# A change to a kernel

A Trainium2 kernel in raw Bass. Each change is traced through the code before it is run; then its result is given, and at the end why.

## The inputs

From the reference program:

~~~python
kernel_name = 'mk_early_fusion_d1_tok_img768_r4_377022'
~~~

The reference program's inputs, by name, type and shape:

~~~text
x: float32 [32, 3, 64, 64]
txt: float32 [32, 32, 192]
L0_tok_gamma: float32 [3840]
L0_tok_beta: float32 [3840]
L0_tok_W: float32 [3840, 192]
L0_tok_b: float32 [192]
L0_attn_w_qkv: float32 [192, 576]
L0_attn_w_proj: float32 [192, 192]
L0_attn_b_proj: float32 [192]
L0_attn_temperature: float32 [12, 1, 1]
L0_ffn_b2: float32 [192]
L0_ffn_W1: int32 [768, 192]
L0_ffn_b1: int32 [768]
L0_ffn_W2: int32 [192, 768]
L0_ffn_gelu_lut: int32 [64]
~~~

## The kernel

This version passes the check below. Parts that the changes do not touch are left out, as marked.

~~~python
from contextlib import ExitStack
import concourse.bass as bass
from concourse import mybir
ALU = mybir.AluOpType
ACT = mybir.ActivationFunctionType
AX = mybir.AxisListType
F32 = mybir.dt.float32
BF16 = mybir.dt.bfloat16
I32 = mybir.dt.int32
ds = bass.ds
P = 128
NB = 32
NTOK = 48
NPATCH = 4
E = 192
EC = 96
C2 = E // EC
T = NTOK // 4
TT = NPATCH
NROW = NB * NTOK
PIX = 16
WIN = PIX + 2
CH = 3
ROWS = CH * WIN
KC = 2 * ROWS
NCH = WIN // 2
NWIN = WIN * ROWS
CF = 6
PATCH_DIM = PIX * PIX * 15
SHIFTS = ((0, 0), (0, -1), (0, 1), (-1, 0), (1, 0))
NS = len(SHIFTS)
ORDER = (0, 1, 2, 3, 4)
HEADS = 12
D = 16
PAIRS = HEADS // 2
KPAD = 64
SCALE = D ** -0.5
NI = NB // 2
EPS = 1e-5
F = 768
FC = F // P
SIGN = (1, 3, 5)
LUT = 64
GT = 4
NG = T // GT
NORM_ACT = 3
NGT = GT * P
MAGIC = 1.5 * 2.0 ** 23
S_IN = 0.02
M1 = 0.02 * 0.01 / 0.05
S_OUT = 0.01 * 0.01
LUT_SHIFT = 118
ZP_G = 120.0
SLOT_OF = (0, 2, 1)
W1_BANKS, W2_BANKS = (2, 4, 5), (5, 6, 7)
Y_BANKS = (0, 1, 3, 7, 0, 1)
HID_BANKS = (4, 5, 6, 0, 1)
B_QK, B_S, B_V, B_X, B_PT, B_O = 0, 1, 3, 4, 5, 7
def later(i, n):
    return not isinstance(i, int) or i >= n
def exists(i):
    return not isinstance(i, int) or 0 <= i < NI
def placement(s, par):
    oy, ox = SHIFTS[s]
    first = 1 + ox
    dx = first + (par - first) % 2
    return dx - first, (dx - par) // 2, par * ROWS + 1 + oy
def build(nc, x, txt, gamma, beta, w_tok, b_tok, w_qkv, w_proj, b_proj, temp, b2, w1, b1, w2, lut, out):
    with ExitStack() as ctx:
        def sb(name, shape, dt=F32):
            return ctx.enter_context(nc.sbuf_tensor(name, shape, dt))
        def sem(name):
            return ctx.enter_context(nc.semaphore(name))
        ps = ctx.enter_context(nc.psum_tensor("ps", [P, 8, 512], F32))
        psb = ps.bitcast(BF16) if hasattr(ps, "bitcast") else ps[:, :, :].bitcast(BF16)
        ident = sb("ident", [P, P])
# ... lines 77 to 107 left out
        hn = sb("hn", [P, T, E])
# ... lines 109 to 111 left out
        hnt = sb("hnt", [EC, C2, NB * KPAD])
        wqkv = sb("wqkv", [EC, C2, 3 * E])
# ... lines 114 to 116 left out
        qs = sb("qs", [P, 2, 3, 2 * KPAD])
        vb = sb("vb", [P, 2, PAIRS, 2, 2, D])
        kc = wa_mem[:, 3000:3000 + 2 * 3 * NTOK].rearrange("p (b s k) -> p b s k", b=2, s=3)
# ... lines 120 to 190 left out
        brow_ready = sem("brow_ready")
        we_ready = sem("we_ready")
        tok_ps = sem("tok_ps")
        h_ready = sem("h_ready")
# ... lines 195 to 197 left out
        hnt_ready = sem("hnt_ready")
# ... lines 199 to 202 left out
        proj_ps, q_ready, kc_ready, k_ready, v_ready = (
            sem(n) for n in ("proj_ps", "q_ready", "kc_ready", "k_ready", "v_ready"))
        scores_ps, masked, max_ready, shifted, probs_ready = (
            sem(n) for n in ("scores_ps", "masked", "max_ready", "shifted", "probs_ready"))
# ... lines 207 to 212 left out
        y_ps, h2_ready, ln2v, ln2s, qb_ready, h2_bias = (
            sem(n) for n in ("y_ps", "h2_ready", "ln2v", "ln2s", "qb_ready", "h2_bias"))
# ... lines 215 to 221 left out
        def window(t):
            lo, hi = max(0, PIX * t - 1), min(64, PIX * t + PIX + 1)
            return xs_rows[:, :, lo:hi], lo - (PIX * t - 1), hi - lo
        def of_window(tile, d0, n):
            return tile.rearrange("p (x r) -> p r x", x=WIN)[:, :, d0:d0 + n]
        count_flat = count[:, :, :, :].rearrange("p x c y -> p (x c y)")
        hnt_tok = hnt[:, :, :].rearrange("p c (b n) -> p c b n", n=KPAD)[:, :, :, 0:NTOK].rearrange(
            "p c b (t q) -> p c t b q", q=4)
# ... lines 230 to 233 left out
        def squares(t):
            return ps[:, 4 + 2 * (t % 2):6 + 2 * (t % 2), :].rearrange("p b k -> p (b k)")[:, 0:NWIN]
        def xt_copy(eng, copy, t, done):
            for c0 in range(0, NCH, 3):
                j = 3 * t + c0 // 3
                eng.wait_ge(xt_ps, j + 1)
                copy(xt[:, t, c0:c0 + 3, :], ps[0:KC, j % 3, 0:3 * P].rearrange("p (c k) -> p c k", c=3)).then_inc(done, 1)
        def place_weights(eng, s):
            eng.wait_ge(wa_zero[s], 1)
            for par in range(2):
                px, ch, at = placement(s, par)
                for c in range(CH):
                    p0 = at + WIN * c
                    eng.dma_start(wa[p0:p0 + PIX, s, ch:ch + 8, :],
                                  w_rows[:, px:PIX:2, s * CH + c, :]).then_inc(w_in[s], 16)
        def hnt_copy(act, t, n):
            act.wait_ge(hnt_ps, n + 1)
            nc.scalar.copy(hnt_tok[:, :, t], ps[0:EC, n % 2, 0:2 * P].rearrange("p (c b q) -> p c b q", c=2, q=4)).then_inc(hnt_ready, 1)
        def layernorm_stats(tiles, then):
            for t in tiles:
                ins = nc.vector.bn_stats(stats[:, t, :], h[:, t])
            then(ins)
            for t in tiles:
                ins = nc.vector.bn_aggr(mv[:, t, :], stats[:, t, :])
            then(ins)
        def normalize(t):
            nc.vector.tensor_scalar(hn[:, t], h[:, t], mv[:, t, 0:1], rstd[:, t:t + 1],
                                    ALU.subtract, ALU.mult).then_inc(hn_ready, 1)
        def turn(pe, t, n):
            pe.wait_ge(hn_ready, (t - TT if t >= TT else T - TT + t) + 1)
            if n >= 2:
                pe.wait_ge(hnt_ready, n - 1)
            for c in range(C2):
                last = nc.tensor.transpose(ps[0:EC, n % 2, c * P:(c + 1) * P], hn[:, t, c * EC:(c + 1) * EC], ident[:, :])
            last.then_inc(hnt_ps, 1)
        block = ctx.enter_context(nc.Block())
        @block.sync
        def _(sp):
            sp.wait_ge(gb_zero, 1)
            sp.dma_start(gb[0:PIX, 0], gamma.rearrange("(y k) -> y k", y=PIX)).then_inc(gb_in, 16)
# ... lines 274 to 276 left out
                lo, hi = max(0, PIX * q - 1), min(64, PIX * q + PIX + 1)
                r0 = lo - (PIX * q - 1)
                sp.dma_start(xs_mem[q:P:NPATCH, :].rearrange("p (c r) -> p c r", c=CH)[:, :, r0 * 64:(r0 + hi - lo) * 64],
                             x[:, :, lo:hi, :].rearrange("b c r x -> b c (r x)")).then_inc(x_in, 16)
            for n, s in enumerate(ORDER):
                place_weights(sp, s)
                if n == 1:
                    sp.dma_start(h[:, TT:T, :], txt.rearrange("b (q t) e -> (b q) t e", t=T - TT)).then_inc(txt_in, 16)
            sp.dma_start(btok[:, :], b_tok.unsqueeze(0)).then_inc(btok_in, 16)
            for a, b, at in ((0, E, 0), (E + P, 2 * E, E), (E, E + P, 2 * P), (2 * E, 3 * E, 2 * E)):
                sp.dma_start(wqkv[:, :, at:at + b - a],
                             w_qkv.rearrange("(c p) n -> p c n", p=EC)[:, :, a:b]).then_inc(wqkv_in, 16)
            sp.dma_start(tempb[:, :], temp.rearrange("h a b -> (a b h)").partition_broadcast(P)).then_inc(temp_in, 16)
            sp.dma_start(bp[:, :], b_proj.partition_broadcast(P)).then_inc(bp_in, 16)
            sp.dma_start(wp[:, :, :], w_proj.rearrange("(c p) n -> p c n", p=EC)).then_inc(wp_in, 16)
            sp.dma_start(lutb[:, :], lut.partition_broadcast(P)).then_inc(lut_in, 16)
            sp.dma_start(b1i[:, :], b1.rearrange("(p i) -> p i", i=FC)).then_inc(b1_in, 16)
            sp.dma_start(w1i[:, :, :], w1.rearrange("(p i) e -> p i e", i=FC)).then_inc(w1_in, 16)
            sp.dma_start(b2b[:, :], b2.partition_broadcast(P)).then_inc(b2_in, 16)
            sp.dma_start(w2i[:, :, :], w2.rearrange("(c p) n -> p c n", p=EC)).then_inc(w2_in, 16)
            for gi in range(NG):
                if gi < NG - 1:
# ... lines 299 to 307 left out
        def _(pool):
            nstep = [0]
            def then(ins):
                nstep[0] += 1
                ins.then_inc(pool_step, 1)
                pool.wait_ge(pool_step, nstep[0])
# ... lines 314 to 347 left out
            for n in range(1, NS):
                pool.wait_ge(wg_ready, n + 1)
                gp.tensor_tensor(we[:, CF:], we[:, CF:], wg[:, n % 2], ALU.add).then_inc(we_pool, 1)
                pool.wait_ge(we_pool, n)
            pool.wait_ge(temp_in, 16)
            then(gp.tensor_tensor(dmask[:, :, :], eye[:, :].unsqueeze(1).broadcast_to([P, HEADS, NTOK]),
                                  tempb[:, :].unsqueeze(2).broadcast_to([P, HEADS, NTOK]), ALU.mult))
            gp.tensor_scalar(dmask[:, :, :], dmask[:, :, :], -1.0, 1.0, ALU.mult, ALU.add).then_inc(dmask_ready, 1)
            pool.wait_ge(bp_in, 16)
            pool.wait_ge(hn_ready, T - TT)
            def add_bias(lo, hi):
                gp.tensor_tensor(h[:, lo:hi], h[:, lo:hi], bp[:, :].unsqueeze(1).broadcast_to([P, hi - lo, E]),
                                 ALU.add).then_inc(h_bias, 1)
            add_bias(TT, T)
            def shift(i, buf):
                pool.wait_ge(max_ready, i + 1)
                gp.tensor_tensor(sm[:, buf], sm[:, buf],
                                 mx[:, buf].unsqueeze(2).broadcast_to([P, HEADS, NTOK]),
                                 ALU.subtract).then_inc(shifted, 1)
            def divide(i, buf):
                pool.wait_ge(rs_ready, i + 1)
                gp.tensor_tensor(pr[:, buf, :, 0:NTOK], pr[:, buf, :, 0:NTOK],
                                 rs[:, buf].unsqueeze(2).broadcast_to([P, HEADS, NTOK]),
                                 ALU.mult).then_inc(divided, 1)
            def own_keys(i, buf):
                pool.wait_ge(kc_ready, 4 * (i + 1))
                if later(i, 2):
                    pool.wait_ge(scores_ps, i - 1)
                gp.tensor_tensor(ks[:, buf], kc[:, buf].unsqueeze(2).broadcast_to([P, 3, 4, NTOK]),
                                 own_head[:, :].unsqueeze(1).unsqueeze(3).broadcast_to([P, 3, 4, NTOK]),
                                 ALU.mult).then_inc(k_ready, 1)
            def step(i, buf):
                if exists(i):
                    shift(i, buf)
                if exists(i - 1):
                    divide(i - 1, 1 - buf)
                if exists(i + 2):
                    own_keys(i + 2, buf)
# ... lines 386 to 396 left out
            def add_constant(gi):
                pool.wait_ge(qn_ready, NORM_ACT * (gi + 1))
                pool.wait_ge(qn_dve, (GT - NORM_ACT) * (gi + 1))
                r = slice(GT * gi, GT * gi + GT)
                gp.tensor_tensor(h[:, r], h[:, r], cb[:, :].unsqueeze(1).broadcast_to([P, GT, E]),
                                 ALU.add).then_inc(h2_bias, 1)
                pool.wait_ge(h2_bias, gi + 1)
            def add_residual(gi):
                for k in range(2):
                    pool.wait_ge(yo_scaled, 2 * gi + k + 1)
                    r = slice(GT * gi + 2 * k, GT * gi + 2 * k + 2)
                    gp.tensor_tensor(yo[:, r], yo[:, r], h[:, r], ALU.add).then_inc(y_ready, 1)
# ... lines 409 to 414 left out
        def _(act):
# ... lines 416 to 422 left out
            def square(t):
                act.wait_ge(centred, 2 * (t + 1))
                if t >= 2:
                    act.wait_ge(sq_summed, t - 1)
                a.square(squares(t), xc[:, t]).then_inc(sq_ready, 1)
            def centre(t):
                src, d0, n = window(t)
                act.wait_ge(mean_ready, t + 1)
                ins = a.activation(of_window(xc[:, t], d0, n), src, ACT.Identity, bias=mean_t[:, t:t + 1])
                if d0 > 0 or n < WIN:
                    col = 0 if d0 > 0 else WIN - 1
                    ins.then_inc(centred, 1)
                    a.activation(xc[:, t, col * ROWS:col * ROWS + ROWS], zcol[:, :], ACT.Identity,
                                 bias=mean_t[:, t:t + 1]).then_inc(centred, 1)
                else:
                    ins.then_inc(centred, 2)
# ... lines 439 to 448 left out
            def times_gamma(n, s):
                act.wait_ge(w_in[s], 16 * 6)
                if n >= 3:
                    act.wait_ge(we_pool, n - 2)
                for k in range(NCH - CF):
                    dst = we[:, CF + k] if n == 0 else wg[:, n % 2, k]
                    ins = a.activation(dst, wa[:, s, CF + k], ACT.Copy, scale=gbp[:, 0, s, CF + k:CF + k + 1])
                ins.then_inc(wg_ready, 1)
# ... lines 457 to 473 left out
            def w_copy(n, banks):
                act.wait_ge(wt_ps, n + 1)
                if n < FC:
                    a.copy(w1t[:, :, n, :], psb[0:EC, banks[n % 3], 0:2 * P].rearrange("p (c k) -> p c k", c=2)).then_inc(wt_ready, 1)
                else:
                    a.mul(w2t[:, n - FC, :], psb[:, banks[n % 3], 0:E], 0.5 if n - FC in SIGN else 1.0).then_inc(wt_ready, 1)
            for u in range(2):
                act.wait_ge(lnv_ready, 2 + u)
                a.sqrt(rstd[:, 2 * u:2 * u + 2], rstd[:, 2 * u:2 * u + 2]).then_inc(lns_ready, 1)
                if u == 0:
                    for t in range(TT + 4, T):
                        hnt_copy(act, t, t - TT)
                    act.wait_ge(w2_in, 16)
                    a.copy(w2b[:, :, :], w2i[:, :, :]).then_inc(w_cast, 1)
                    hnt_copy(act, 0, T - TT)
                    hnt_copy(act, 1, T - TT + 1)
                    for n in range(FC):
                        w_copy(n, W1_BANKS)
            act.wait_ge(lns_ready, 3)
            a.activation(warm[:, :], rstd[:, 0:1], ACT.Exp).then_inc(exp_table, 1)
            hnt_copy(act, 2, T - TT + 2)
            hnt_copy(act, 3, T - TT + 3)
            def q_copy(i, buf, bank=B_QK):
                act.wait_ge(kc_ready, 4 * (i + 1))
                if later(i, 2):
                    act.wait_ge(scores_ps, i - 1)
                for m in range(2):
                    at = slice(KPAD * m, KPAD * m + NTOK)
                    src = ps[:, bank, 0:2 * EC].rearrange("p (s k) -> p s k", s=2)[:, :, m * NTOK:(m + 1) * NTOK]
                    a.mul(qs[KPAD * m:KPAD * m + KPAD, buf, 0:2, at], src[0:KPAD], SCALE).then_inc(q_ready, 1)
                    a.mul(qs[KPAD * m:KPAD * m + KPAD, buf, 2, at], src[KPAD:P, 0], SCALE).then_inc(q_ready, 1)
            def v_copy(i, buf):
                act.wait_ge(pv_ps, i + 1)
                if later(i, 2):
                    act.wait_ge(o_ps, i - 1)
                for m in range(2):
                    for eo in range(2):
                        a.copy(vb[KPAD * eo:KPAD * eo + KPAD, buf, :, m, eo, 0:D],
                               ps[KPAD * m:KPAD * m + KPAD, B_V, 0:E].rearrange(
                                   "p (j e d) -> p j e d", e=2, d=D)[:, :, eo]).then_inc(v_ready, 1)
            def exp(i, buf):
                act.wait_ge(shifted, i + 1)
                if later(i, 2):
                    act.wait_ge(pt_ps, i - 1)
                a.activation(pr[:, buf, :, 0:NTOK], sm[:, buf], ACT.Exp).then_inc(probs_ready, 1)
            def stage(i, buf):
                if later(i, 2):
                    act.wait_ge(pv_ps, i - 1)
                a.copy(hp[:, buf], hnt[:, :, ds(i * 2 * KPAD, 2 * KPAD)]).then_inc(hp_ready, 1)
            def pt_copy(i, buf):
                act.wait_ge(pt_ps, i + 1)
                if later(i, 2):
                    act.wait_ge(o_ps, i - 1)
                a.copy(pt[:, buf], ps[:, B_PT:B_PT + 2, :].rearrange("p b k -> p (b k)")[:, 0:PAIRS * P].rearrange(
                    "p (j m k) -> p j m k", j=PAIRS, m=2)[:, :, :, 0:NTOK]).then_inc(pt_ready, 1)
            def aot_copy(i):
                act.wait_ge(o_ps, i + 1)
                o = ps[0:EC, B_O, 0:C2 * 2 * NTOK].rearrange("p (c m k) -> p c m k", c=2, m=2)
                for c in range(C2):
                    a.copy(aot_img[:, c, :, ds(2 * i, 2), :].rearrange("p t m q -> p m t q"),
                           o[:, c].rearrange("p m (t q) -> p m t q", q=4)).then_inc(aot_ready, 1)
            act.wait_ge(pads_zero, 5)
            q_copy(0, 0)
            q_copy(1, 1, B_X)
            stage(0, 0)
            for n in range(FC, 2 * FC):
                w_copy(n, W2_BANKS)
            act.wait_ge(wsum_bank, 1)
            a.copy(wsum[:, :], ps[:, B_O, 0:E]).then_inc(wsum_ps, 1)
            def step(i, buf):
                if exists(i - 3):
                    aot_copy(i - 3)
                if exists(i - 2):
                    pt_copy(i - 2, buf)
                if exists(i):
                    exp(i, buf)
                if exists(i + 2):
                    q_copy(i + 2, buf)
                if exists(i + 1):
                    stage(i + 1, 1 - buf)
                if exists(i):
                    v_copy(i, buf)
            for i in range(4):
                step(i, i % 2)
            with act.Fori(4, NI - 3, 2) as i:
                step(i, 0)
                step(i + 1, 1)
            step(NI - 2, 0)
            step(NI - 1, 1)
            a.sqrt(warm[:, :], rstd[:, 0:1]).then_inc(sqrt_table, 1)
            for i in range(NI, NI + 3):
                step(i, i % 2)
            n_steps = act.value_load(steps_i[0:1, 0:1], min_val=0, max_val=LUT)
            def ln2_std(gi):
                act.wait_ge(ln2v, gi + 1)
                a.sqrt(rstd[:, GT * gi:GT * gi + GT], rstd[:, GT * gi:GT * gi + GT]).then_inc(ln2s, 1)
            def ln2_norm(gi):
                act.wait_ge(rq_ready, 2 * (gi + 1))
                if gi >= 2:
                    act.wait_ge(qb_ready, gi - 1)
                for k in range(NORM_ACT):
                    t = GT * gi + k
                    a.activation(qn[:, gi % 2, k], h[:, t], ACT.Identity, bias=bq[:, t:t + 1],
                                 scale=rq[:, t:t + 1]).then_inc(qn_ready, 1)
            def qt_copy(gi):
                act.wait_ge(qt_ps, gi + 1)
                if gi >= 2:
                    act.wait_ge(f1_ps, FC * (gi - 1))
                a.copy(qt[:, gi % 2], psb[0:EC, 2, :].rearrange("p (c k) -> p c k", c=2)).then_inc(qt_ready, 1)
            def signs(gi, chunks=SIGN):
                for n in chunks:
                    job = FC * gi + n
                    act.wait_ge(f1_ps, job + 1)
                    if gi >= 2:
                        act.wait_ge(f2_ps, 2 * (gi - 1))
                    with act.If(n_steps < 2):
                        a.activation(g[:, gi % 2, n, :], ps[:, HID_BANKS[job % len(HID_BANKS)], :], ACT.Sign,
                                     bias=afast[:, n:n + 1]).then_inc(g_act, 1)
            def scale_out(gi):
                for k in range(2):
                    act.wait_ge(f2_ps, 2 * gi + k + 1)
                    r = slice(GT * gi + 2 * k, GT * gi + 2 * k + 2)
                    a.activation(yo[:, r], ps[:, 7 if k else 3, 0:2 * E].rearrange("p (t e) -> p t e", t=2), ACT.Copy,
                                 scale=sfin[:, 0:1]).then_inc(yo_scaled, 1)
# ... lines 598 to 613 left out
        def _(dve):
            v = nc.vector
            nstep = [0]
            def then(ins):
                nstep[0] += 1
                ins.then_inc(dve_step, 1)
                dve.wait_ge(dve_step, nstep[0])
# ... lines 621 to 643 left out
            def variance(t):
                dve.wait_ge(sq_ready, t + 1)
                v.scalar_tensor_tensor(squares(t), squares(t), 1.0, count_flat, ALU.mult, ALU.mult,
                                       accum_out=var_t[:, t:t + 1]).then_inc(sq_summed, 1)
            def fold(n, s):
                dve.wait_ge(w_in[s], 16 * 6)
                for ch in range(CF):
                    scale = gbp[:, 0, s, ch:ch + 1]
                    if n == 0:
                        ins = v.tensor_scalar(we[:, ch], wa[:, s, ch], scale, None, ALU.mult)
                    else:
                        ins = v.scalar_tensor_tensor(we[:, ch], wa[:, s, ch], scale, we[:, ch], ALU.mult, ALU.add)
                    if n == NS - 1:
                        ins.then_inc(we_ready, 1)
                    elif ch == CF - 1:
                        then(ins)
# ... lines 660 to 681 left out
            def steps_of_table():
                dve.wait_ge(lut_in, 16)
                dve.wait_ge(b1_in, 16)
                dve.wait_ge(pads_zero, 5)
                v.tensor_copy(b1f[:, :], b1i[:, :])
                v.tensor_copy(kf[:, :], kidx[:, :])
                then(v.tensor_copy(lf[:, :], lutb[:, :]))
                v.memset(df[:, 0:1], 0.0)
                v.tensor_tensor(df[:, 1:LUT], lf[:, 1:LUT], lf[:, 0:LUT - 1], ALU.subtract)
                v.tensor_tensor(lcol[:, 2:3], lf[:, LUT - 1:LUT], lf[:, 0:1], ALU.subtract)
                then(v.tensor_scalar(th0[:, :], kf[:, :], 250.0, -250.0 * LUT_SHIFT - 125.0, ALU.mult, ALU.add))
                then(v.tensor_scalar(thr[:, :], th0[:, :], M1, MAGIC, ALU.mult, ALU.add))
                then(v.tensor_scalar(thr[:, :], thr[:, :], MAGIC - LUT_SHIFT, None, ALU.subtract))
                then(v.tensor_tensor(thr[:, :], thr[:, :], kf[:, :], ALU.is_lt))
                then(v.tensor_tensor(thr[:, :], thr[:, :], th0[:, :], ALU.add))
                then(v.tensor_scalar(nz[:, :], df[:, :], 0.0, None, ALU.not_equal))
                then(v.tensor_reduce(lcol[:, 0:1], nz[:, :], AX.X, ALU.add))
                then(v.tensor_tensor(nz[:, :], nz[:, :], thr[:, :], ALU.mult))
                then(v.tensor_reduce(lcol[:, 1:2], nz[:, :], AX.X, ALU.add))
                then(v.tensor_copy(steps_i[:, :], lcol[:, 0:1]))
                then(v.tensor_scalar(tfast[:, :], b1f[:, :], -1.0, lcol[:, 1:2], ALU.mult, ALU.add))
                v.tensor_scalar(afast[:, :], tfast[:, :], -1.0, 0.5, ALU.mult, ALU.add)
                v.tensor_tensor(tall[:, :, :], thr[:, :].unsqueeze(1).broadcast_to([P, FC, LUT]),
                                b1f[:, :].unsqueeze(2).broadcast_to([P, FC, LUT]), ALU.subtract)
                then(v.tensor_scalar(lcol[:, 3:4], lcol[:, 0:1], 1.5, None, ALU.is_gt))
                v.tensor_scalar(lcol[:, 4:5], lcol[:, 2:3], -1.0, 1.0, ALU.mult, ALU.add)
                then(v.tensor_scalar(lcol[:, 5:6], lcol[:, 3:4], -0.5, 0.5, ALU.mult, ALU.add))
                v.tensor_tensor(lcol[:, 6:7], lcol[:, 4:5], lcol[:, 3:4], ALU.mult)
                then(v.tensor_tensor(lcol[:, 7:8], lcol[:, 5:6], lcol[:, 2:3], ALU.mult))
                v.tensor_scalar(sfin[:, :], lcol[:, 6:7], lcol[:, 2:3], S_OUT, ALU.add, ALU.mult)
                then(v.tensor_scalar(cbf[:, :], lcol[:, 7:8], lf[:, 0:1], ZP_G, ALU.add, ALU.add))
                then(v.tensor_scalar(cbf[:, :], cbf[:, :], S_OUT, None, ALU.mult))
            dve.wait_ge(brow_ready, 1)
            for u in range(2):
                r = slice(2 * u, 2 * u + 2)
                for t in range(2 * u, 2 * u + 2):
                    dve.wait_ge(tok_ps, t + 1)
                    v.scalar_tensor_tensor(h[:, t], ps[:, 4 + t, 0:E], rstd_t[:, t:t + 1], brow[:, :],
                                           ALU.mult, ALU.add).then_inc(h_ready, 1)
                dve.wait_ge(h_ready, 2 * u + 2)
                layernorm_stats(range(2 * u, 2 * u + 2), then)
                v.tensor_scalar(rstd[:, r], mv[:, r, 1], EPS, None, ALU.add).then_inc(lnv_ready, 1)
                dve.wait_ge(lns_ready, 2 + u)
                then(v.reciprocal(rstd[:, r], rstd[:, r]))
                for t in range(2 * u, 2 * u + 2):
                    normalize(t)
                if u == 0:
                    steps_of_table()
            dve.wait_ge(dmask_ready, 1)
            def k_copy(i, buf, bank=B_QK):
                dve.wait_ge(proj_ps, i + 1)
                if later(i, 2):
                    dve.wait_ge(k_ready, i - 1)
                for m in range(2):
                    src = ps[:, bank, EC:3 * EC].rearrange("p (s k) -> p s k", s=2)[:, :, m * NTOK:(m + 1) * NTOK]
                    v.tensor_copy(kc[KPAD * m:KPAD * m + KPAD, buf, 1:3], src[KPAD:P]).then_inc(kc_ready, 1)
                    v.tensor_copy(kc[KPAD * m:KPAD * m + KPAD, buf, 0], src[0:KPAD, 1]).then_inc(kc_ready, 1)
            def mask(i, buf):
                dve.wait_ge(scores_ps, i + 1)
                if later(i, 2):
                    dve.wait_ge(probs_ready, i - 1)
                v.tensor_tensor(sm[:, buf].rearrange("p (s n) k -> p s (n k)", s=3),
                                ps[:, B_S:B_S + 2, :].rearrange("p b (s k) -> p (b s) k", s=2)[:, 0:3, 0:4 * NTOK],
                                dmask[:, :, :].rearrange("p (s n) k -> p s (n k)", s=3), ALU.mult).then_inc(masked, 1)
            def row_max(i, buf):
                dve.wait_ge(masked, i + 1)
                v.tensor_reduce(mx[:, buf], sm[:, buf], AX.X, ALU.max).then_inc(max_ready, 1)
            def row_sum(i, buf):
                dve.wait_ge(probs_ready, i + 1)
                if later(i, 2):
                    dve.wait_ge(divided, i - 1)
                v.tensor_reduce(rs[:, buf], pr[:, buf, :, 0:NTOK], AX.X, ALU.add).then_inc(summed, 1)
                dve.wait_ge(summed, i + 1)
                v.reciprocal(rs[:, buf], rs[:, buf]).then_inc(rs_ready, 1)
            dve.wait_ge(ready, 2)
            k_copy(0, 0)
            k_copy(1, 1, B_X)
            mask(0, 0)
            row_max(0, 0)
            def step(i, buf):
                if exists(i + 2):
                    k_copy(i + 2, buf)
                if exists(i + 1):
                    mask(i + 1, 1 - buf)
                    row_max(i + 1, 1 - buf)
                row_sum(i, buf)
            for i in range(4):
                step(i, i % 2)
# ... lines 770 to 778 left out
            dve.wait_ge(h_bias, 2)
            def residual(u):
                r = slice(2 * u, 2 * u + 2)
                dve.wait_ge(y_ps, u + 1)
                v.tensor_tensor(h[:, r], h[:, r], ps[:, Y_BANKS[u], 0:2 * E].rearrange("p (t e) -> p t e", t=2),
                                ALU.add).then_inc(h2_ready, 1)
                dve.wait_ge(h2_ready, u + 1)
                for t in range(2 * u, 2 * u + 2):
                    v.bn_stats(stats[:, t, :], h[:, t]).then_inc(stats_ready, 1)
            def variances(gi):
                r = slice(GT * gi, GT * gi + GT)
                dve.wait_ge(stats_ready, GT * (gi + 1))
                for t in range(GT * gi, GT * gi + GT):
                    ins = v.bn_aggr(mv[:, t, :], stats[:, t, :])
                then(ins)
                v.tensor_scalar(rstd[:, r], mv[:, r, 1], EPS, None, ALU.add).then_inc(ln2v, 1)
            def factors(gi):
                r = slice(GT * gi, GT * gi + GT)
                dve.wait_ge(ln2s, gi + 1)
                then(v.reciprocal(rq[:, r], rstd[:, r]))
                then(v.tensor_scalar(rq[:, r], rq[:, r], 1.0 / S_IN, None, ALU.mult))
                v.scalar_tensor_tensor(bq[:, r], mv[:, r, 0], -1.0, rq[:, r], ALU.mult, ALU.mult).then_inc(rq_ready, 2)
                dve.wait_ge(rq_ready, 2 * (gi + 1))
            def normalize_last(gi):
                for k in range(NORM_ACT, GT):
                    t = GT * gi + k
                    v.tensor_scalar(qn[:, gi % 2, k], h[:, t], rq[:, t:t + 1], bq[:, t:t + 1],
                                    ALU.mult, ALU.add).then_inc(qn_dve, 1)
            def quantize(gi):
                dve.wait_ge(qn_dve, (GT - NORM_ACT) * (gi + 1))
                dve.wait_ge(qn_ready, NORM_ACT * (gi + 1))
                then(v.tensor_scalar(qr[:, gi % 2], qn[:, gi % 2], -128.0, 127.0, ALU.max, ALU.min))
                if gi >= 2:
                    dve.wait_ge(qt_ps, gi - 1)
                v.tensor_scalar(qb[:, gi % 2], qr[:, gi % 2], MAGIC, MAGIC, ALU.add, ALU.subtract).then_inc(qb_ready, 1)
# ... lines 814 to 843 left out
            def finish(gi):
                dve.wait_ge(h2_bias, gi + 1)
                for k in range(2):
                    r = slice(GT * gi + 2 * k, GT * gi + 2 * k + 2)
                    dve.wait_ge(f2_ps, 2 * gi + k + 1)
                    v.scalar_tensor_tensor(yo[:, r], ps[:, 7 if k else 3, 0:2 * E].rearrange("p (t e) -> p t e", t=2),
                                           sfin[:, 0:1], h[:, r], ALU.mult, ALU.add).then_inc(y_last, 1)
# ... lines 851 to 853 left out
            factors(0)
            normalize_last(0)
            residual(2)
            quantize(0)
            residual(3)
            variances(1)
            factors(1)
            normalize_last(1)
            residual(4)
            residual(5)
            variances(2)
            quantize(1)
            factors(2)
            normalize_last(2)
            steps_of(0)
# ... lines 869 to 873 left out
        def _(pe):
            mm = nc.tensor.matmul
            tr = nc.tensor.transpose
            def keep_clock(n, bank):
                for _ in range(n):
                    mm(ps[:, bank, 0:P], ones[:, :], ones[:, :], start=True, stop=True)
# ... lines 880 to 894 left out
            def turn_windows(t):
                pe.wait_ge(centred, 2 * (t + 1))
                for c0 in range(0, NCH, 3):
                    j = 3 * t + c0 // 3
                    if 3 <= j < 6:
                        pe.wait_ge(xt_dve, j - 2)
                    elif j >= 6:
                        pe.wait_ge(xt_act, j - 5)
                    for k in range(3):
                        last = tr(ps[0:KC, j % 3, k * P:(k + 1) * P], xc[:, t, (c0 + k) * KC:(c0 + k + 1) * KC], ident[:, :])
                    last.then_inc(xt_ps, 1)
            def bias_row(n, s):
                pe.wait_ge(w_in[s], 16 * 6)
                for ch in range(NCH):
                    j = (n * NCH + ch) % 4
                    last = mm(ps[32 * j:32 * j + 32, 3, 0:E], gbp[:, 1, s, ch:ch + 1].broadcast_to([KC, 32]), wa[:, s, ch],
                              start=(n == 0 and ch < 4), stop=(n == NS - 1 and ch >= NCH - 4),
                              tile_position=(0, 32 * j), skip_group_check=True)
                if n == NS - 1:
                    last.then_inc(bpart_ps, 1)
# ... lines 915 to 923 left out
            for t in range(TT):
# ... lines 925 to 934 left out
                if t == 0:
                    pe.wait_ge(bpart_ready, 1)
                    pe.wait_ge(btok_in, 16)
                    mm(ps[:, 3, 0:E], ones[:, :], bpart[:, :], start=True, stop=False)
                    mm(ps[:, 3, 0:E], ones[0:1, :], btok[:, :], start=False, stop=True).then_inc(brow_ps, 1)
                if t == 2:
                    turn(pe, 0, T - TT)
                    turn(pe, 1, T - TT + 1)
            def turn_weights(n, banks):
                if n % FC >= 3:
                    pe.wait_ge(wt_ready, n - 2)
                bank = banks[n % 3]
                for c in range(C2):
                    if n < FC:
                        last = tr(psb[0:EC, bank, c * P:(c + 1) * P], w1b[:, n, c * EC:(c + 1) * EC], identb[:, :])
                    else:
                        last = tr(psb[:, bank, c * EC:(c + 1) * EC], w2b[:, c, n - FC:F:FC], identb[0:EC, 0:EC])
                last.then_inc(wt_ps, 1)
            pe.wait_ge(w_cast, 1)
            pe.wait_ge(ready, 2)
            pe.wait_ge(h_ready, 2)
            for n in range(FC):
                turn_weights(n, W1_BANKS)
                keep_clock(1, 3)
            keep_clock(6, 3)
            for t in range(2, TT):
                turn(pe, t, T - TT + t)
            keep_clock(4, 2)
            pe.wait_ge(wqkv_in, 16 * 4)
            pe.wait_ge(hnt_ready, T)
            pe.wait_ge(pads_zero, 5)
            def project(i, buf, bank=B_QK):
                if later(i, 2):
                    pe.wait_ge(q_ready, 4 * i)
                for m in range(3):
                    for c in range(C2):
                        last = mm(ps[:, bank, m * EC:(m + 1) * EC], wqkv[:, c, m * P:(m + 1) * P],
                                  hnt[:, c, ds(i * 2 * KPAD, 2 * KPAD)].rearrange("p (m k) -> p m k", m=2)[:, :, 0:NTOK], start=(c == 0), stop=(c == 1))
                last.then_inc(proj_ps, 1)
            def project_values(i, buf):
                pe.wait_ge(hp_ready, i + 1)
                if later(i, 1):
                    pe.wait_ge(v_ready, 4 * i)
                for c in range(C2):
                    last = mm(ps[:, B_V, 0:E], hp[:, buf, c], wqkv[:, c, 2 * E:3 * E], start=(c == 0), stop=(c == 1))
                last.then_inc(pv_ps, 1)
            def scores(i, buf):
                pe.wait_ge(q_ready, 4 * (i + 1))
                pe.wait_ge(k_ready, i + 1)
                if later(i, 1):
                    pe.wait_ge(masked, i)
                for n, slot in enumerate(SLOT_OF):
                    last = mm(ps[:, B_S + n // 2, (n % 2) * 256:(n % 2) * 256 + 4 * NTOK], qs[:, buf, slot],
                              ks[:, buf, slot].rearrange("p n k -> p (n k)"), start=True, stop=True)
                last.then_inc(scores_ps, 1)
            def turn_probs(i, buf):
                pe.wait_ge(divided, i + 1)
                if later(i, 1):
                    pe.wait_ge(pt_ready, i)
                for j in range(PAIRS):
                    last = tr(ps[:, B_PT + j // 4, (j % 4) * P:(j % 4) * P + P],
                              pr[:, buf, 2 * j:2 * j + 2, :].rearrange("p e k -> p (e k)"), ident[:, :])
                last.then_inc(pt_ps, 1)
            def values(i, buf):
                pe.wait_ge(pt_ready, i + 1)
                pe.wait_ge(v_ready, 4 * (i + 1))
                if later(i, 1):
                    pe.wait_ge(aot_ready, 2 * i)
                for c in range(C2):
                    for m in range(2):
                        for k in range(3):
                            j = 3 * c + k
                            last = mm(ps[32 * k:32 * k + 32, B_O, (2 * c + m) * NTOK:(2 * c + m + 1) * NTOK],
                                      vb[:, buf, j, m].rearrange("p e d -> p (e d)"), pt[:, buf, j, m],
                                      start=True, stop=True, tile_position=(0, 32 * k))
                last.then_inc(o_ps, 1)
            project(0, 0)
            project(1, 1, B_X)
            scores(0, 0)
            pe.wait_ge(w_cast, 2)
            for n in range(FC, 2 * FC):
                turn_weights(n, W2_BANKS)
            pe.wait_ge(wt_ready, 2 * FC)
            for n in range(FC):
                last = mm(ps[:, B_O, 0:E], onesb[:, 1 if n in SIGN else 0], w2t[:, n], start=(n == 0), stop=(n == FC - 1))
            last.then_inc(wsum_bank, 1)
            def step(i, buf):
                if exists(i + 2):
                    project(i + 2, buf)
                if exists(i + 1):
                    scores(i + 1, 1 - buf)
                if exists(i):
                    project_values(i, buf)
                if exists(i - 2):
                    values(i - 2, buf)
                if exists(i - 1):
                    turn_probs(i - 1, 1 - buf)
            for i in range(4):
                if i == 2:
                    pe.wait_ge(wsum_ps, 1)
                step(i, i % 2)
            with pe.Fori(4, NI - 3, 2) as i:
                step(i, 0)
                step(i + 1, 1)
            for i in range(NI - 2, NI + 2):
                step(i, i % 2)
            keep_clock(3, B_QK)
            pe.wait_ge(aot_ready, 2 * NI)
            pe.wait_ge(wp_in, 16)
            for u in range(T // 2):
                if u >= 4:
                    pe.wait_ge(h2_ready, u - 3)
                for t in range(2):
                    tile = 2 * u + t
                    for c in range(C2):
                        last = mm(ps[:, Y_BANKS[u], t * E:(t + 1) * E], aot[:, c, tile * P:(tile + 1) * P], wp[:, c],
                                  start=(c == 0), stop=(c == 1))
                last.then_inc(y_ps, 1)
            def turn_q(gi):
                pe.wait_ge(qb_ready, gi + 1)
                if gi >= 1:
                    pe.wait_ge(qt_ready, gi)
                for c in range(C2):
                    for k in range(GT):
                        last = tr(psb[0:EC, 2, (GT * c + k) * P:(GT * c + k + 1) * P],
                                  qb[:, gi % 2, k, c * EC:(c + 1) * EC], identb[:, :])
                last.then_inc(qt_ps, 1)
            def wait_steps(gi, n):
                mine = [k for k in range(FC) if (k in SIGN) == (n in SIGN)]
                pe.wait_ge(g_act if n in SIGN else g_dve, len(mine) * gi + mine.index(n) + 1)
            def ffn_in(gi, chunks=range(FC)):
                pe.wait_ge(qt_ready, gi + 1)
                for n in chunks:
                    job = FC * gi + n
                    if job >= len(HID_BANKS):
                        wait_steps(*divmod(job - len(HID_BANKS), FC))
                    elif HID_BANKS[job] in Y_BANKS:
                        pe.wait_ge(h2_ready, T // 2)
                    for c in range(C2):
                        last = mm(ps[:, HID_BANKS[job % len(HID_BANKS)], :], w1t[:, c, n], qt[:, gi % 2, c, :],
                                  start=(c == 0), stop=(c == 1))
                    last.then_inc(f1_ps, 1)
            def ffn_out(gi):
                pe.wait_ge(h2_ready, 4)
                pe.wait_ge(g_dve, (FC - len(SIGN)) * (gi + 1))
                pe.wait_ge(g_act, len(SIGN) * (gi + 1))
                for k in range(2):
                    if gi >= 1:
                        pe.wait_ge(yo_scaled, 2 * (gi - 1) + k + 1)
                    for t in range(2):
                        for n in range(FC):
                            last = mm(ps[:, 7 if k else 3, t * E:(t + 1) * E], g[:, gi % 2, n, (2 * k + t) * P:(2 * k + t + 1) * P],
                                      w2t[:, n], start=(n == 0), stop=(n == FC - 1))
                    last.then_inc(f2_ps, 1)
            turn_q(0)
            pe.wait_ge(h2_ready, 3)
            keep_clock(6, 3)
            ffn_in(0, range(FC - 1))
            keep_clock(5, 3)
            turn_q(1)
            keep_clock(4, 3)
            ffn_in(0, (FC - 1,))
            ffn_in(1)
# ... lines 1098 to 1102 left out
_INS = ["x", "txt", "L0_tok_gamma", "L0_tok_beta", "L0_tok_W", "L0_tok_b", "L0_attn_w_qkv", "L0_attn_w_proj",
        "L0_attn_b_proj", "L0_attn_temperature", "L0_ffn_b2", "L0_ffn_W1", "L0_ffn_b1", "L0_ffn_W2",
        "L0_ffn_gelu_lut"]
def kernel(**inputs):
# ... lines 1107 to 1112 left out
    for name in _INS:
        a = _np.ascontiguousarray(inputs[name])
        arrays[f"in_{name}"] = a
        args.append(nc.dram_tensor(f"in_{name}", a.shape, _mybir.dt.from_np(a.dtype), kind="ExternalInput").ap())
    args.append(nc.dram_tensor("out_h", (NB, NTOK, E), F32, kind="ExternalOutput").ap())
# ... lines 1118 to 1121 left out
~~~

## The check

Each version is built for the chip and then run in the instruction-level simulator with its race detector on. The run must end, and the outputs must be finite and agree with the reference within bounds. A version can fail by a data race, a semaphore race, a deadlock, NaN or inf, wrong values, a read of memory that it has not written, or a refusal by the build. The simulator fills memory that was never written with NaN and refuses most reads of bytes that still belong to an earlier tile.

## Change 1, to the kernel above

~~~diff
--- before.py
+++ after.py
@@ -52,10 +52,10 @@
 LUT_SHIFT = 118
 ZP_G = 120.0
 SLOT_OF = (0, 2, 1)
-W1_BANKS, W2_BANKS = (2, 4, 5), (5, 6, 7)
+W1_BANKS, W2_BANKS = (4, 5, 6), (5, 6, 7)
 Y_BANKS = (0, 1, 3, 7, 0, 1)
 HID_BANKS = (4, 5, 6, 0, 1)
-B_QK, B_S, B_V, B_X, B_PT, B_O = 0, 1, 3, 4, 5, 7
+B_QK, B_QK2, B_S, B_V, B_PT, B_O = 0, 4, 1, 3, 5, 7
 def later(i, n):
     return not isinstance(i, int) or i >= n
 def exists(i):
@@ -248,7 +248,7 @@
                                   w_rows[:, px:PIX:2, s * CH + c, :]).then_inc(w_in[s], 16)
         def hnt_copy(act, t, n):
             act.wait_ge(hnt_ps, n + 1)
-            nc.scalar.copy(hnt_tok[:, :, t], ps[0:EC, n % 2, 0:2 * P].rearrange("p (c b q) -> p c b q", c=2, q=4)).then_inc(hnt_ready, 1)
+            nc.scalar.copy(hnt_tok[:, :, t], ps[0:EC, n % 3, 0:2 * P].rearrange("p (c b q) -> p c b q", c=2, q=4)).then_inc(hnt_ready, 1)
         def layernorm_stats(tiles, then):
             for t in tiles:
                 ins = nc.vector.bn_stats(stats[:, t, :], h[:, t])
@@ -261,10 +261,10 @@
                                     ALU.subtract, ALU.mult).then_inc(hn_ready, 1)
         def turn(pe, t, n):
             pe.wait_ge(hn_ready, (t - TT if t >= TT else T - TT + t) + 1)
-            if n >= 2:
-                pe.wait_ge(hnt_ready, n - 1)
+            if n >= 3:
+                pe.wait_ge(hnt_ready, n - 2)
             for c in range(C2):
-                last = nc.tensor.transpose(ps[0:EC, n % 2, c * P:(c + 1) * P], hn[:, t, c * EC:(c + 1) * EC], ident[:, :])
+                last = nc.tensor.transpose(ps[0:EC, n % 3, c * P:(c + 1) * P], hn[:, t, c * EC:(c + 1) * EC], ident[:, :])
             last.then_inc(hnt_ps, 1)
         block = ctx.enter_context(nc.Block())
         @block.sync
@@ -280,7 +280,7 @@
                              x[:, :, lo:hi, :].rearrange("b c r x -> b c (r x)")).then_inc(x_in, 16)
             for n, s in enumerate(ORDER):
                 place_weights(sp, s)
-                if n == 1:
+                if n == 3:
                     sp.dma_start(h[:, TT:T, :], txt.rearrange("b (q t) e -> (b q) t e", t=T - TT)).then_inc(txt_in, 16)
             sp.dma_start(btok[:, :], b_tok.unsqueeze(0)).then_inc(btok_in, 16)
             for a, b, at in ((0, E, 0), (E + P, 2 * E, E), (E, E + P, 2 * P), (2 * E, 3 * E, 2 * E)):
@@ -493,13 +493,14 @@
             a.activation(warm[:, :], rstd[:, 0:1], ACT.Exp).then_inc(exp_table, 1)
             hnt_copy(act, 2, T - TT + 2)
             hnt_copy(act, 3, T - TT + 3)
-            def q_copy(i, buf, bank=B_QK):
+            def q_copy(i, buf):
                 act.wait_ge(kc_ready, 4 * (i + 1))
                 if later(i, 2):
                     act.wait_ge(scores_ps, i - 1)
                 for m in range(2):
                     at = slice(KPAD * m, KPAD * m + NTOK)
-                    src = ps[:, bank, 0:2 * EC].rearrange("p (s k) -> p s k", s=2)[:, :, m * NTOK:(m + 1) * NTOK]
+                    at_pair = (2 * buf + m) * NTOK
+                    src = ps[:, B_QK, 0:4 * EC].rearrange("p (s k) -> p s k", s=2)[:, :, at_pair:at_pair + NTOK]
                     a.mul(qs[KPAD * m:KPAD * m + KPAD, buf, 0:2, at], src[0:KPAD], SCALE).then_inc(q_ready, 1)
                     a.mul(qs[KPAD * m:KPAD * m + KPAD, buf, 2, at], src[KPAD:P, 0], SCALE).then_inc(q_ready, 1)
             def v_copy(i, buf):
@@ -534,7 +535,7 @@
                            o[:, c].rearrange("p m (t q) -> p m t q", q=4)).then_inc(aot_ready, 1)
             act.wait_ge(pads_zero, 5)
             q_copy(0, 0)
-            q_copy(1, 1, B_X)
+            q_copy(1, 1)
             stage(0, 0)
             for n in range(FC, 2 * FC):
                 w_copy(n, W2_BANKS)
@@ -560,9 +561,10 @@
                 step(i + 1, 1)
             step(NI - 2, 0)
             step(NI - 1, 1)
+            step(NI, 0)
+            step(NI + 1, 1)
             a.sqrt(warm[:, :], rstd[:, 0:1]).then_inc(sqrt_table, 1)
-            for i in range(NI, NI + 3):
-                step(i, i % 2)
+            step(NI + 2, 0)
             n_steps = act.value_load(steps_i[0:1, 0:1], min_val=0, max_val=LUT)
             def ln2_std(gi):
                 act.wait_ge(ln2v, gi + 1)
@@ -728,12 +730,13 @@
                 if u == 0:
                     steps_of_table()
             dve.wait_ge(dmask_ready, 1)
-            def k_copy(i, buf, bank=B_QK):
+            def k_copy(i, buf):
                 dve.wait_ge(proj_ps, i + 1)
                 if later(i, 2):
                     dve.wait_ge(k_ready, i - 1)
                 for m in range(2):
-                    src = ps[:, bank, EC:3 * EC].rearrange("p (s k) -> p s k", s=2)[:, :, m * NTOK:(m + 1) * NTOK]
+                    at = 2 * EC + (2 * buf + m) * NTOK
+                    src = ps[:, B_QK:B_QK2 + 1:B_QK2 - B_QK, at:at + NTOK]
                     v.tensor_copy(kc[KPAD * m:KPAD * m + KPAD, buf, 1:3], src[KPAD:P]).then_inc(kc_ready, 1)
                     v.tensor_copy(kc[KPAD * m:KPAD * m + KPAD, buf, 0], src[0:KPAD, 1]).then_inc(kc_ready, 1)
             def mask(i, buf):
@@ -755,7 +758,7 @@
                 v.reciprocal(rs[:, buf], rs[:, buf]).then_inc(rs_ready, 1)
             dve.wait_ge(ready, 2)
             k_copy(0, 0)
-            k_copy(1, 1, B_X)
+            k_copy(1, 1)
             mask(0, 0)
             row_max(0, 0)
             def step(i, buf):
@@ -857,9 +860,9 @@
             quantize(0)
             residual(3)
             variances(1)
+            residual(4)
             factors(1)
             normalize_last(1)
-            residual(4)
             residual(5)
             variances(2)
             quantize(1)
@@ -952,25 +955,27 @@
                 last.then_inc(wt_ps, 1)
             pe.wait_ge(w_cast, 1)
             pe.wait_ge(ready, 2)
-            pe.wait_ge(h_ready, 2)
+            pe.wait_ge(h_ready, 3)
+            pe.wait_ge(brow_ready, 1)
             for n in range(FC):
                 turn_weights(n, W1_BANKS)
                 keep_clock(1, 3)
             keep_clock(6, 3)
             for t in range(2, TT):
                 turn(pe, t, T - TT + t)
-            keep_clock(4, 2)
+            keep_clock(4, 3)
             pe.wait_ge(wqkv_in, 16 * 4)
             pe.wait_ge(hnt_ready, T)
             pe.wait_ge(pads_zero, 5)
-            def project(i, buf, bank=B_QK):
+            def project(i):
                 if later(i, 2):
                     pe.wait_ge(q_ready, 4 * i)
-                for m in range(3):
+                for m, (bank, at) in enumerate(((B_QK, 0), (B_QK, 2 * EC), (B_QK2, 2 * EC))):
                     for c in range(C2):
-                        last = mm(ps[:, bank, m * EC:(m + 1) * EC], wqkv[:, c, m * P:(m + 1) * P],
-                                  hnt[:, c, ds(i * 2 * KPAD, 2 * KPAD)].rearrange("p (m k) -> p m k", m=2)[:, :, 0:NTOK], start=(c == 0), stop=(c == 1))
-                last.then_inc(proj_ps, 1)
+                        last = mm(ps[:, bank, at:at + 2 * EC], wqkv[:, c, m * P:(m + 1) * P],
+                                  hnt[:, c, ds(i * 2 * KPAD, 4 * KPAD)].rearrange("p (m k) -> p m k", m=4)[:, :, 0:NTOK],
+                                  start=(c == 0), stop=(c == 1))
+                last.then_inc(proj_ps, 2)
             def project_values(i, buf):
                 pe.wait_ge(hp_ready, i + 1)
                 if later(i, 1):
@@ -1008,8 +1013,7 @@
                                       vb[:, buf, j, m].rearrange("p e d -> p (e d)"), pt[:, buf, j, m],
                                       start=True, stop=True, tile_position=(0, 32 * k))
                 last.then_inc(o_ps, 1)
-            project(0, 0)
-            project(1, 1, B_X)
+            project(0)
             scores(0, 0)
             pe.wait_ge(w_cast, 2)
             for n in range(FC, 2 * FC):
@@ -1019,12 +1023,14 @@
                 last = mm(ps[:, B_O, 0:E], onesb[:, 1 if n in SIGN else 0], w2t[:, n], start=(n == 0), stop=(n == FC - 1))
             last.then_inc(wsum_bank, 1)
             def step(i, buf):
-                if exists(i + 2):
-                    project(i + 2, buf)
+                if exists(i + 2) and buf == 0:
+                    project(i + 2)
                 if exists(i + 1):
                     scores(i + 1, 1 - buf)
                 if exists(i):
                     project_values(i, buf)
+                if isinstance(i, int) and i >= NI:
+                    keep_clock(2, B_QK)
                 if exists(i - 2):
                     values(i - 2, buf)
                 if exists(i - 1):
@@ -1038,12 +1044,12 @@
                 step(i + 1, 1)
             for i in range(NI - 2, NI + 2):
                 step(i, i % 2)
-            keep_clock(3, B_QK)
+            keep_clock(4, B_QK)
             pe.wait_ge(aot_ready, 2 * NI)
             pe.wait_ge(wp_in, 16)
-            for u in range(T // 2):
-                if u >= 4:
-                    pe.wait_ge(h2_ready, u - 3)
+            def out_proj(u):
+                if Y_BANKS[u] in Y_BANKS[:u]:
+                    pe.wait_ge(h2_ready, Y_BANKS.index(Y_BANKS[u]) + 1)
                 for t in range(2):
                     tile = 2 * u + t
                     for c in range(C2):
@@ -1069,7 +1075,7 @@
                     if job >= len(HID_BANKS):
                         wait_steps(*divmod(job - len(HID_BANKS), FC))
                     elif HID_BANKS[job] in Y_BANKS:
-                        pe.wait_ge(h2_ready, T // 2)
+                        pe.wait_ge(h2_ready, T // 2 - Y_BANKS[::-1].index(HID_BANKS[job]))
                     for c in range(C2):
                         last = mm(ps[:, HID_BANKS[job % len(HID_BANKS)], :], w1t[:, c, n], qt[:, gi % 2, c, :],
                                   start=(c == 0), stop=(c == 1))
@@ -1086,9 +1092,10 @@
                             last = mm(ps[:, 7 if k else 3, t * E:(t + 1) * E], g[:, gi % 2, n, (2 * k + t) * P:(2 * k + t + 1) * P],
                                       w2t[:, n], start=(n == 0), stop=(n == FC - 1))
                     last.then_inc(f2_ps, 1)
+            for u in range(T // 2 - 1):
+                out_proj(u)
             turn_q(0)
-            pe.wait_ge(h2_ready, 3)
-            keep_clock(6, 3)
+            out_proj(T // 2 - 1)
             ffn_in(0, range(FC - 1))
             keep_clock(5, 3)
             turn_q(1)
~~~

### Trace

1. Diff in order.
 - Constants: `W1_BANKS` (2,4,5) becomes (4,5,6); `B_X` goes, `B_QK2 = 4` arrives.
 - `hnt_copy`/`turn`: bank n%2 becomes n%3; the `hnt_ready` wait is n-2 from n=3.
 - Sync: the `txt` DMA follows weight set n==3.
 - `q_copy`, `k_copy`: offsets chosen by `buf`; `k_copy` reads banks 0 and 4 by a strided slice.
 - ACT: the sqrt warm-up follows steps NI and NI+1.
 - DVE: `residual(4)` precedes `factors(1)`.
 - PE: waits `h_ready` 3 and `brow_ready` 1; `keep_clock(4, 3)`; `project(i)` does two indices and increments `proj_ps` by 2; extra `keep_clock` on bank 0; `out_proj` split around `turn_q(0)`; the `ffn_in` bank wait is computed; the `h2_ready` 3 wait and `keep_clock(6, 3)` go.

2. W1 banks. Can a transpose overwrite token results in banks 4, 5, 6? DVE reads `ps[:, 4 + t, 0:E]` and increments `h_ready` for each t. Value 3 covers t=0,1,2, hence banks 4,5,6. Does the larger wait form a cycle? The third increment needs DVE to finish u=0, which waits `lns_ready` 2; ACT gives that before any `w_copy`. It also needs `tok_ps` 3, produced by the token loop ahead of these transposes. No cycle. `brow_ready` is already waited on by DVE before `h_ready`, so that new wait is satisfiable and protects bank 3.

3. Turns with three banks. n=3 reuses bank 0 and waits `hnt_ready` 1, the copy of n=0. n=8 uses bank 2, last used at n=5, and waits 7. n=11 uses bank 2 after n=8 and waits 9. Each wait covers the previous tenant. The writer and reader both use n%3. What of `xt` data in bank 2 (j=11) before n=2? The text turns and the waits before the token matmuls lie in left-out lines, so this is undecided here. Afterwards, `pe.wait_ge(hnt_ready, T)` precedes `project` and `scores`, so banks 0, 1 and 2 are free for them.

4. Text DMA. It now stands behind `wa_zero` waits for four weight sets. The printed lines show no dependence of those clears on `txt`; the clears themselves are left out.

5. `project` shapes. i=0 reads columns 0 to 255 of `hnt`; i=14 reads 1792 to 2047, and the width is 32*64 = 2048. Four groups of 48 give 192 output columns. Placement: q at bank 0, 0:192; m=1 at bank 0, 192:384; m=2 at bank 4, 192:384. All lie within 512 fp32. The m=1 `start` clears the written bits of bank 0, but the m=0 group has finished, and PSUM data survives a bit clear, so its values stay.

6. Readers. `q_copy` with buf=1, m=1: `at_pair` = 144, taking 144:192 in both halves of `0:4 * EC`: q from bank 0 0:192 and m=1 from 192:384. `k_copy`: `at` = 192+144 = 336 up to 384 in banks 0 and 4, shape [128,2,48]. The step is four banks, 2048 elements along the partition, and partitions come from dim 0 alone, so the operand is of a legal form. `src[0:KPAD, 1]` is m=2, as before.

7. Project counts. Initial 0; Python steps 0 and 2 give 2 and 4; the loop i=4..12 gives 6..14; steps 14 and 15 give none. Eight calls make `proj_ps` 16, and `k_copy(15)` asks 16. `project(4)` waits `q_ready` 16, meaning q copies 0..3. `q_copy(3)` needs `kc_ready` 16, and `k_copy(3)` needs `proj_ps` 4, already given by `project(2)`. `scores_ps` 2 comes in PE step 0. The chain makes progress, and because each q copy waits for its k copies, bank 4 is free too. Bank 4's W1 copies precede ACT's last `hnt_copy`, which `hnt_ready` T covers.

8. Simultaneous reads. Can `q_copy(0)` on ACT and `k_copy(1)` on DVE read bank 0 together? `q_copy(0)` starts at `kc_ready` 4, while `k_copy(1)` waits only `proj_ps` 2, already reached. Yes: columns 0:384 on ACT and 240:288 and 288:336 on DVE share bank 0 and partitions; this recurs at each pair. Before, separate banks or the next `project` prevented it. The Trainium skill's PSUM page says two engines on one bank and quadrant collide on silicon, reads against reads included. As memory dependence, however, neither access writes, so no value depends on their order. Whether the simulator's detector counts two reads is not shown by the code. This remains the real exposure.

9. Bank 0 clock matmuls. At steps 16 and 17 PE writes bank 0. `scores(15)` in step 14 waited `q_ready` 64, so both `q_copy(15)` and its preceding k copies have finished. Bank 0 is free, and `out_proj(0)` follows on PE.

10. ACT tail. Steps 16 and 17 contain only copies; the last `exp` is in step 15. `step(NI + 2, 0)` does `aot_copy(15)` alone. All three tail steps remain, with their parities.

11. `out_proj`. u=4 waits `h2_ready` 1, u=5 waits 2, matching banks 0 and 1 read by residuals 0 and 1. Could `turn_q(0)` before `out_proj(5)` block? It needs `quantize(0)`, which needs `residual(2)` and `y_ps` 3; five projections are issued first. DVE asks for `y_ps` 6 only at `residual(5)`. No cycle appears.

12. DVE order. `variances(1)` waits `stats_ready` 8, met by residuals 0 to 3. `residual(4)` touches tiles 8 and 9, while `factors(1)` uses 4..7. Disjoint.

13. `ffn_in` waits. Reversed `Y_BANKS` is (1,0,7,3,1,0): bank 0 gives 6-1 = 5, bank 1 gives 6-0 = 6. These are residuals 4 and 5, the last readers. The removed wait guarded bank 3 from the clock matmuls; those now come after job 3, which waited `h2_ready` 5, above the 3 that `residual(2)` supplies. `residual(5)` sits behind `factors(1)`, hence ACT's `ln2_std(1)`, whose call is left out; the prior code also needed `h2_ready` 6 in the first chunk run, and `out_proj(5)` is issued before it.

14. Weighing. No printed unordered write, wrong index or cycle was found. The riskiest access is the concurrent bank 0 read of step 8; its overwrite hazard is closed by `pe.wait_ge(q_ready, 4 * i)`, but the read pair itself stays unordered. The hidden bank 2 handover is second. The forecast is a pass, with a PSUM conflict as the main alternative.

Verdict before the run: it passes the check (chance of passing: 69 in 100).

### Result

The version failed with a data race.

~~~text
PsumBankConflict: PSUM bank conflict (core 0): Activation READ(ps) and the earlier DVE READ(ps) both use PSUM bank 0, partitions 64-95, and nothing orders them: the earlier instruction is DVE instruction #133 and engine Activation is only synchronized with DVE instructions through #130.
Prior Instruction I-989 : DVE TensorCopy out=[dt.float32@wa_mem_set+556152:[[8640, 64], [1, 96]]] in=[dt.float32@ps_set+262480:[[4096, 64], [2048, 2], [1, 48]]]  update:S[kc_ready]++1
Current Instruction I-427 : ACT Activation out=[dt.float32@qs_set+256:[[768, 64], [1, 48]]] in=[dt.float32@ps_set+262144:[[4096, 64], [1, 48]], 0, 0.25, 0] func=ActivationFunctionType.Identity  update:S[q_ready]++1
~~~

## Trying a fix

Step 8 names this pair: I-427 is `q_copy(0)` reading bank 0, I-989 (DVE #133) is `k_copy(1)`, offset 336. Counted reads conflict; `kc_ready` 4 reaches only #130. Each `q_copy` must wait for both k copies of its pair; delaying `k_copy(1)` would hold DVE instead.

~~~diff
--- before.py
+++ after.py
@@ -495,5 +495,5 @@
             hnt_copy(act, 3, T - TT + 3)
             def q_copy(i, buf):
-                act.wait_ge(kc_ready, 4 * (i + 1))
+                act.wait_ge(kc_ready, 4 * (i + 2 - buf))
                 if later(i, 2):
                     act.wait_ge(scores_ps, i - 1)
~~~

Indices 0 and 1 now wait for 8, indices 14 and 15 for 64, the final count. The next pair's k copies follow `project`, which waits for these q copies. The new risk is a cycle: `k_copy(i + 1)` stands behind `row_sum(i - 2)`, but its `exp(i - 2)` precedes `q_copy(i)` on ACT, and scores for `i - 1` need only older q copies. A later fault in left-out tail lines could still appear. Chance of passing: 87 in 100.

The patched version passed the check.

The pass confirms that waiting for the pair's K copies cures the conflict at every even index, in the loop too; odd indices wait for the same count as before. It gives up the overlap of an even `q_copy` with the next `k_copy`, including the multiplies on partitions 0 to 63, which shared no bank and quadrant with it. The paired projection stays. The patched version was not run on a chip.

## Why change 1 failed

The rule is on the Trainium skill's PSUM page, and the run applies it: two engines must not use one bank and quadrant unordered, even for reads. In the passing kernel `B_X` kept the first two indices in separate banks; later, `project(i + 1)` waited on `q_ready` for `q_copy(i)` before `k_copy(i + 1)` could begin. On a chip, colliding reads raise an error and mostly return wrong data, so the outputs would be at risk whenever the two overlap.

The trace in hindsight. Step 8 found the pair, called it the real exposure, and still played it down: "no value depends on their order. Whether the simulator's detector counts two reads is not shown by the code." The first half holds only as a memory dependence and does not make the pair harmless: by the PSUM page cited there, readers that collide mostly get wrong data. The second is true of the code, but the page counts reads against reads. The two waits written in that step already showed that nothing orders the pair. Step 14 then ranked the open pair below a pass.

Step 8's columns are also wrong. `q_copy(0, 0)` reads 0:48, 48:96, 192:240 and 240:288; `k_copy(1, 1)` reads 288:336 and 336:384. No columns overlap, but the rule goes by bank and quadrant. In bank 0 the two share only partitions 64 to 127, since the `src[0:KPAD, 1]` copy reads bank 4. "This recurs at each pair" agrees with the printed waits: before the patch nothing orders `q_copy(2, 0)` against `k_copy(3, 1)`.

Step 3 has a wrong number: with `n - 2`, n=8 waits `hnt_ready` 6, not 7. Six still covers the copy of n=5, so that step's conclusion stands.

To carry over. When a change packs the outputs of two iterations into one PSUM bank, check that any two accesses to that bank by different engines in the same quadrant are ordered, by a wait or a chain of waits, even where both only read and their columns are disjoint.
